# A change to a kernel

A Trainium2 kernel in raw Bass. Each change is traced through the code before it is run; then its result is given, and at the end why.

## The inputs

From the reference program:

~~~python
kernel_name = 'mk_macaron_d1_jaxref_r4_948a5a'
_drawn_inputs = setup_inputs
def setup_inputs(seed: int=0):
    np.random.seed(seed)
    _w = jnp.asarray
    def _L0_attn_setup():
        import jax, jax.numpy as jnp
        import numpy as np
        B, T, D, K = (4, 512, 512, 4)
        LN_EPS = 1e-05
        def _gated_scan(lam, z):
            b, t, d = z.shape
            k = lam.shape[0]
            a = jnp.broadcast_to(lam.astype(z.dtype), (b, t, d, k))
            zb = jnp.broadcast_to(z[..., None], (b, t, d, k))
            def combine(c1, c2):
                a1, b1 = c1
                a2, b2 = c2
                return (a1 * a2, b2 + a2 * b1)
            _, m = jax.lax.associative_scan(combine, (a, zb), axis=1)
            return m
        key = jax.random.key(seed)
        k_x, k_w = jax.random.split(key, 2)
        x = jax.random.normal(k_x, (B, T, D), dtype=jnp.float32)
        W = jax.random.normal(k_w, (D, D), dtype=jnp.float32) / np.sqrt(D)
        lam0 = jnp.asarray([0.999, 0.99, 0.9, 0.999], dtype=jnp.float32)
        lam_logit = jnp.log(lam0 / (1.0 - lam0))
        eta = jnp.asarray([1.0, 1.0, 1.0, 0.1], dtype=jnp.float32)
        gamma = jnp.ones((D,), dtype=jnp.float32)
        beta = jnp.zeros((D,), dtype=jnp.float32)
        return {'x': x, 'W': W, 'lam_logit': lam_logit, 'eta': eta, 'gamma': gamma, 'beta': beta}
    _L0_attn_in = _L0_attn_setup()
    def _L0_ffn_setup():
        import jax, jax.numpy as jnp
        import numpy as np
        DIM_IN = 512
        DIM_HIDDEN = 2048
        key = jax.random.key(seed)
        k_x, k_g, k_u, k_d = jax.random.split(key, 4)
        s_in = 1.0 / np.sqrt(DIM_IN)
        s_hid = 1.0 / np.sqrt(DIM_HIDDEN)
        x = jax.random.normal(k_x, (4, 512, DIM_IN), dtype=jnp.float32)
        w_gate = jax.random.uniform(k_g, (DIM_HIDDEN, DIM_IN), jnp.float32, -s_in, s_in)
        w_up = jax.random.uniform(k_u, (DIM_HIDDEN, DIM_IN), jnp.float32, -s_in, s_in)
        w_down = jax.random.uniform(k_d, (DIM_IN, DIM_HIDDEN), jnp.float32, -s_hid, s_hid)
        return {'x': x, 'w_gate': w_gate, 'w_up': w_up, 'w_down': w_down}
    _L0_ffn_in = _L0_ffn_setup()
    _d = {'L0_attn_x': _L0_attn_in['x'], 'L0_attn_W': _L0_attn_in['W'], 'L0_attn_lam_logit': _L0_attn_in['lam_logit'], 'L0_attn_eta': _L0_attn_in['eta'], 'L0_attn_gamma': _L0_attn_in['gamma'], 'L0_attn_beta': _L0_attn_in['beta'], 'L0_ffn_w_gate': _L0_ffn_in['w_gate'], 'L0_ffn_w_up': _L0_ffn_in['w_up'], 'L0_ffn_w_down': _L0_ffn_in['w_down']}
    _x0 = _d['L0_attn_x']
    _d['L0_attn_x'] = jax.random.normal(jax.random.fold_in(jax.random.key(seed), 1), (4, 512, 512), dtype=_x0.dtype)
    del _x0
    return _d
def setup_inputs(seed=0):
    import zlib
    import numpy as np
    out = dict(_drawn_inputs(seed))
    spreads = {'L0_attn_gamma': (1.0, 0.2), 'L0_attn_beta': (0.0, 0.1)}
    factors = {}
    for name, (base, spread) in spreads.items():
        noise = np.random.default_rng([zlib.crc32(name.encode()), seed]).standard_normal(out[name].shape)
        drawn = base * np.exp(spread * noise) if base else spread * noise
        out[name] = jnp.asarray(drawn.astype(out[name].dtype))
    for name, factor in factors.items():
        out[name] = (out[name] * factor).astype(out[name].dtype)
    return out
~~~

## The kernel

This version passes the check below. Parts that the changes do not touch are left out, as marked.

~~~python
from contextlib import ExitStack
import concourse.bass as bass
from concourse import mybir
F32 = mybir.dt.float32
F32R = mybir.dt.float32r
ALU = mybir.AluOpType
ACT = mybir.ActivationFunctionType
P = 128
# ... lines 9 to 14 stand in the diff
    K = lam_logit_in.shape[0]
    DT = D // P
    ST = tokens // P
    W = DT * P
    HALF = W // 2
    PH = 4
# ... lines 21 to 26 stand in the diff
            return ctx.enter_context(nc.sbuf_tensor(name, shape, dt))
        def sem(name):
            return ctx.enter_context(nc.semaphore(name))
        with nc.sbuf_tensor("xt_front", [P, 5, 4, tokens], F32), \
# ... lines 31 to 42 stand in the diff
        h_t = sb("h_t", [P, DT, tokens])
        gb = sb("gb", [P, 2, D])
        zw = sb("zw", [P, 2, W], F32R)
        ident = sb("ident", [P, P])
        lam = sb("lam", [P, K])
        lam_tmp = sb("lam_tmp", [P, 2, K])
# ... lines 49 to 64 left out
        dn_raw = gb
# ... lines 66 to 73 left out
            return k - 1
# ... lines 75 to 81 stand in the diff
            return ctx.enter_context(nc.psum_tensor(name, [P, 512], F32))
        ps_a, ps_b, ps_c = bank("ps_a"), bank("ps_b"), bank("ps_c")
# ... lines 84 to 89 stand in the diff
        def chain_bank(si):
            return ps_d[0] if si == 1 else ps_b if si % 2 else ps_a
        def p2_bank(si):
            return ps_d[1] if si == 1 else ps_a if si % 2 else ps_b
        def p5_bank(si):
            return ps_d[2] if si == 1 else ps_c
# ... lines 96 to 122 left out
        def sg(name):
            return tmp[:, {"11": 0, "12": 1, "21": 2, "22": 3}[name], :]
        def p1s(si):
            return hid1[:, 13 + si, :] if si < 2 else tmp[:, 4, :]
        def u2s(si):
            return tmp[:, 5 + si % 2, :]
# ... lines 129 to 134 stand in the diff
        def raw(l, half):
            return tmp[:, 4 * l + 2 * half:4 * l + 2 * half + 2, :]
        x_raw = {B11: raw(0, 0), B21: raw(0, 1), B22: raw(1, 1), T2: hid1[:, 0:2, :], T1: hid1[:, 2:4, :],
                 T3: hid1[:, 4:6, :], T4: hid1[:, 6:8, :]}
        b12 = raw(1, 0)
        def parts(k, op):
            if k == 0:
                return (T2, T3, T1, T4).index(op) + 1
            return 4 + 7 * (k - 1) + op + 1
        def first_part(r, part):
            op = 5 * (r // 4)
            return xt[:, op:op + 2, part, :, r % 4 * P:(r % 4 + 1) * P]
        def a21_part(u, part):
# ... lines 148 to 153 stand in the diff
            return hid1[:, (6 if j < 4 else 14) + k % 2, :]
        def zw_raw(j):
            return hid1[:, 12 + j % 2, :]
# ... lines 157 to 160 left out
        dn_raw_arrived = [sem(f"dn_raw_arrived{u}") for u in range(2)]
# ... lines 162 to 168 left out
        dn_stored = [sem(f"dn_stored{u}") for u in range(DN)]
        zw_stored = sem("zw_stored")
        items_stored = [sem(f"items_stored{u}") for u in range(2)]
        gua_loaded = [sem(f"gua_loaded{u}") for u in range(2)]
# ... lines 173 to 178 stand in the diff
        const_set = sem("const_set")
# ... lines 180 to 188 left out
        p1_done, p2_done, p3_done = sem("p1_done"), sem("p2_done"), sem("p3_done")
        p4_done, p5_done, p6_done, p7_done = sem("p4_done"), sem("p5_done"), sem("p6_done"), sem("p7_done")
# ... lines 191 to 196 stand in the diff
        silu_loaded = sem("silu_loaded")
# ... lines 198 to 208 left out
        xhi_ready = sem("xhi_ready")
# ... lines 210 to 215 stand in the diff
        lo0_ready = sem("lo0_ready")
        d1lo_ready = sem("d1lo_ready")
        zlo_ready = sem("zlo_ready")
        xlo_ready = sem("xlo_ready")
# ... lines 220 to 225 stand in the diff
        post_mv_done, post_ve_done = sem("post_mv_done"), sem("post_ve_done")
# ... lines 227 to 239 left out
        def wait(eng, semaphore, n):
            if n > 0:
                eng.wait_ge(semaphore, n)
        def dn_loads(n):
            return len(range(16 + (n - 16) % DN, n + 1, DN))
        block = ctx.enter_context(nc.Block())
        @block.sync
        def _(sp):
            x_v = x_in.rearrange("b (s p) d -> b p s d", p=P)
            out_v = out.rearrange("b (s p) d -> b p s d", p=P)
            def load_x_unit(r):
                sp.dma_start(x_tok[:, r, :], x_v[r // ST, :, r % ST, :]).then_inc(x_unit[r], 16)
            def load_stage(k):
# ... lines 253 to 259 left out
                elif k > 4:
                    last = 16 if k == 17 else k - 2
                    sp.wait_ge(gua_lo, made(last))
                    sp.wait_ge(gub_lo, made(last))
# ... lines 264 to 266 left out
                sp.dma_start(stage[u][:, 0:8:6, :],
                             w_ffn_in[2 * q + 1, :, base:base + W].rearrange("p (a n) -> p a n", a=2)
# ... lines 269 to 274 stand in the diff
                wait(sp, zw_lo, j - 1)
# ... lines 276 to 284 left out
            def keep_item(k, item):
# ... lines 286 to 289 left out
                sp.dma_start(gu_kept[k % SETS, :, item], gu[:, k % 2, item, :, :].bitcast(F32)
# ... lines 291 to 297 stand in the diff
            def fetch_a(g):
                sp.wait_ge(p7_done, upto(g - 2))
                sp.dma_start(gu[:, g % 2, 0:4, :, :].bitcast(F32), gu_kept[g % SETS, :, 0:4]
                             ).then_inc(gua_loaded[g % 2], 16)
            def fetch_b(g):
                sp.wait_ge(p3_done, upto(g - 2))
# ... lines 304 to 313 stand in the diff
                if j == 0:
# ... lines 315 to 326 left out
            def store_unit(b, q):
                sp.dma_start(out_v[b, :, q, :], x_tok[:, b * ST + q, :]).then_inc(out_stored, 16)
            def store_tile(b):
                sp.dma_start(out_v[b], x_tok[:, b * ST:(b + 1) * ST, :]).then_inc(out_stored, 16)
# ... lines 331 to 340 left out
            for k in range(2, SETS):
# ... lines 342 to 358 left out
                if k == 4:
                    sp.dma_start(x_tok[:, 8:12, :], x_v[2]).then_inc(x_late[0], 16)
# ... lines 361 to 363 left out
                if 6 <= k < 10:
# ... lines 365 to 376 stand in the diff
            sp.wait_ge(dn_stored[3], 16 * 4)
            fetch_dn(19)
            for n in range(16 + DN, 32 + DN):
                fetch_dn(n)
# ... lines 381 to 389 left out
            for p in range(1, PH):
                for si in range(SETS):
# ... lines 392 to 399 left out
                    if si == 1:
# ... lines 401 to 405 left out
# ... lines 406 to 417 stand in the diff
                    if p in (1, 2) and m < 0:
                        load_back(p, 0, m + 4)
                    if p in (1, 2) and 4 <= m < 8:
# ... lines 421 to 436 stand in the diff
# ... lines 437 to 439 left out
                elif si == 2:
                    act.wait_ge(t_step, 4 * p + 3)
                elif si % 2:
                    act.wait_ge(c11_done, upto(g - 1))
# ... lines 444 to 472 left out
            def silu_of(g, name):
# ... lines 474 to 483 left out
                if name == "21":
                    if q > 0:
                        act.wait_ge(lo0_ready, 16 * p + 2 * q)
                    if p == 0 and q == 1:
                        act.wait_ge(t_step, 4)
                    elif q == 0:
                        act.wait_ge(t_step, 4 * p + 4)
                        act.wait_ge(xlo_ready, parts(p, B21))
                    act.wait_ge(p4_done, upto(g))
# ... lines 493 to 500 stand in the diff
                act.wait_ge(sums_ready, made(k))
                if k < 4:
                    act.wait_ge(plain_done, 6 if k == 2 else 8)
                else:
                    act.wait_ge(p7_done, upto(k - 2))
                    act.wait_ge(gua_stored[k % 2], (k - 2) // 2 * 16)
                act.copy(gu[:, k % 2, 0:4, 0, :], stage[place(k)][:, 1:5, :]).then_inc(gua_hi, 1)
# ... lines 508 to 531 left out
            def first_silu(name):
                act.wait_ge(plain_done, {"11": 1, "21": 2, "12": 5, "22": 6}[name])
                ps = {"11": ps_a, "21": ps_b, "12": ps_c, "22": aux}[name]
                done = {"11": silu11, "21": silu21, "12": silu12, "22": silu22}[name]
                act.activation(first_sg(name), ps[:, :], ACT.Silu).then_inc(done, 1)
            def dn_hi_of(h):
# ... lines 538 to 544 stand in the diff
                act.copy(zw[:, 0, :], zw_raw(j)).then_inc(zw_hi, 1)
            def place_z_first(p, q0, q1):
                if q0 == 12:
# ... lines 548 to 550 left out
                    wait(act, zlo_ready, 8 * (p - 1))
# ... lines 552 to 591 left out
            def hi_x(k, op):
# ... lines 593 to 596 left out
                if op in (T2, T3, T1, T4):
                    act.wait_ge(t_step, 4 * k + {T1: 1, T2: 2, T3: 3, T4: 4}[op])
                if op in (T4, B22) and k > 0:
                    act.wait_ge(second_placed, 12 * k)
                if op == T4 and k == 0:
                    act.wait_ge(plain_done, 8)
# ... lines 603 to 614 stand in the diff
            for r in (1, 3, 5, 7):
                act.dma_start(x_tok[:, r, :], x_v[r // ST, :, r % ST, :]).then_inc(x_unit[r], 16)
# ... lines 617 to 671 left out
            for p in range(PH):
# ... lines 673 to 675 left out
                for si in range(2, SETS):
# ... lines 677 to 699 left out
                    if not up:
                        silu_of(g, "22")
# ... lines 702 to 707 stand in the diff
                            act.wait_ge(lam_arrived, 16)
# ... lines 709 to 716 left out
                    if beside and si == 11:
# ... lines 718 to 723 stand in the diff
                d1_hi(p, 2)
                for m in range(16):
                    if m + 3 < 16:
                        d1_hi(p, m + 3)
                    if p < PH - 1:
# ... lines 729 to 750 left out
        def _(pool):
            def sums(k):
# ... lines 753 to 755 left out
                pool.tensor_tensor(w[:, 5, :], w[:, 0, :], w[:, 6, :], ALU.add).then_inc(sum_step, 1)
                pool.tensor_tensor(w[:, 3, :], w[:, 2, :], w[:, 0, :], ALU.subtract).then_inc(sum_step, 1)
                pool.wait_ge(sum_step, 3 * (k - 2) + 1)
# ... lines 759 to 764 stand in the diff
                pool.tensor_tensor(lnx_rstd[:, r], lnx_ve[:, r], minus_half[:, 0:r.stop - r.start],
                                   ALU.pow).then_inc(lnx_rstd_done, 1)
            def place_second(k):
                pool.wait_ge(x_blocks_turned, 8 * k)
                pool.wait_ge(lo0_ready, 16 * k)
                pool.wait_ge(lnx_rstd_done, 4 * k + 4)
                for q in range(12):
                    wait(pool, second_placed, 12 * (k - 1) + q)
# ... lines 773 to 806 left out
            for k in range(2, SETS + 1):
# ... lines 808 to 813 stand in the diff
            rstd_x(1, 2)
# ... lines 815 to 839 left out
        def _(dve):
# ... lines 841 to 852 left out
            def c12(g):
                si = g % SETS
                dve.wait_ge(u2_copied, upto(g))
                dve.wait_ge(p3_done, upto(g))
                dst = u2s(si) if si % 2 else sg("12")
                dve.tensor_tensor(dst, u2s(si), p5_bank(si)[:, :], ALU.add).then_inc(c12_done, 1)
            def gated11(g):
                p, q = g // SETS, g % SETS // 2
# ... lines 861 to 867 stand in the diff
# ... lines 868 to 870 left out
                dve.tensor_tensor(hid1[:, 2 * q + 1, :], u3s(g % SETS), sg("22"), ALU.mult).then_inc(hid1_done, 1)
            def gated12(g):
                p, q = g // SETS, g % SETS // 2
                dve.wait_ge(c12_done, upto(g))
                dve.wait_ge(silu12, 8 * p + q + 1)
                dve.tensor_tensor(hid1[:, 2 * q, :], u2s(g % SETS), sg("12"), ALU.mult).then_inc(hid1_done, 1)
            def gated21(g):
# ... lines 878 to 884 stand in the diff
                dve.wait_ge(hi0_ready, 16 * p + 2 * q + odd + 1)
                v = hid0_sum(g, odd)
                dve.tensor_tensor(hid0[:, odd, 1, :], v, hid0[:, odd, 0, :].bitcast(F32), ALU.subtract
                                  ).then_inc(lo0_ready, 1)
            def gu_lo_a(k):
                dve.wait_ge(gua_hi, made(k))
                dve.tensor_tensor(gu[:, k % 2, 0:4, 1, :], stage[place(k)][:, 1:5, :],
                                  gu[:, k % 2, 0:4, 0, :].bitcast(F32), ALU.subtract).then_inc(gua_lo, 1)
# ... lines 893 to 913 left out
            def first_gated(name):
                dve.wait_ge({"11": silu11, "21": silu21, "12": silu12, "22": silu22}[name], 1)
                dve.wait_ge(plain_done, {"11": 3, "21": 4, "12": 7, "22": 8}[name])
                if name in ("12", "22"):
                    dve.wait_ge(t_step, 4)
                    dve.wait_ge(xlo_ready, parts(0, T2))
                ps = {"11": ps_d[0], "21": ps_d[1], "12": ps_d[2], "22": ps_d[3]}[name]
                dst = {"11": first_sg("11"), "21": first_sg("21"), "12": hid1[:, 0, :], "22": hid1[:, 1, :]}[name]
                done = {"11": hid11_done, "21": hid21_done, "12": hid1_done, "22": hid1_done}[name]
# ... lines 923 to 930 stand in the diff
# ... lines 931 to 1101 left out
                    stats_x(1, si - 9)
# ... lines 1103 to 1108 stand in the diff
# ... lines 1109 to 1116 left out
            def before_c12(p, si):
# ... lines 1118 to 1123 stand in the diff
                    if si == 3:
# ... lines 1125 to 1173 left out
            def one_set(p, si):
# ... lines 1175 to 1182 left out
                if up:
                    lo0(g, 0)
# ... lines 1185 to 1194 stand in the diff
                dve.wait_ge(lam_steps, 1)
                dve.reciprocal(lam[:, :], lam_tmp[:, 0, :]).then_inc(lam_steps, 1)
                dve.wait_ge(lam_steps, 2)
            def window(p):
# ... lines 1199 to 1289 left out
            for p in range(PH):
                if p > 0:
                    first_quad(p)
                for si in range(2, SETS):
# ... lines 1294 to 1300 stand in the diff
                pe.matmul(dst, a_hi, b_hi, start=start, stop=False, skip_group_check=chained)
                pe.matmul(dst, a_hi, b_lo, start=False, stop=False, skip_group_check=chained)
                return pe.matmul(dst, a_lo, b_hi, start=False, stop=stop, skip_group_check=chained)
            def six(dst, g, item, op, start):
                for k in range(2):
                    a = slice(k * P, (k + 1) * P)
                    last = three(dst[:, :], gu[:, g % 2, item, 0, a], gu[:, g % 2, item, 1, a],
# ... lines 1308 to 1376 left out
            def prod3(g):
                operand(g, B22)
                pe.wait_ge(c22_done, upto(g))
                six(p5_bank(g % SETS), g, S4, B22, False).then_inc(p3_done, 1)
            def down_ready(n):
                if n < HT:
                    pe.wait_ge(dn_lo, n + 1)
                else:
                    pe.wait_ge(dn_loaded[n % DN], 16 * dn_loads(n))
# ... lines 1386 to 1393 stand in the diff
                if h == 0:
                    pe.wait_ge(hid21_done, 8 * p + 1)
                    if p == 0:
                        pe.wait_ge(hid11_done, 1)
                    else:
                        pe.wait_ge(c11_done, upto(16 * p + 1))
                down0(p, h, 0)
                down0(p, h, 1)
            def down0_end(p, h):
                if h == 0:
                    if p == 0:
                        pe.wait_ge(hid1_done, 2)
                    else:
                        pe.wait_ge(c12_done, upto(16 * p + 1))
                down0(p, h, 2)
                down0(p, h, 3).then_inc(d_done, 1)
            def down1(p, m):
# ... lines 1411 to 1414 left out
                for q in range(ST):
                    if m == 0:
                        if q == 0:
                            pe.wait_ge(c11_done, upto(16 * p + 15))
                        if q == 1:
                            pe.wait_ge(hid21_done, 8 * p + 8)
                        if q == 2:
                            pe.wait_ge(c12_done, upto(16 * p + 15))
# ... lines 1423 to 1433 stand in the diff
            def plain_part(dst, u, row, col, w_part, x_part, c=slice(0, tokens)):
                for j in range(2):
                    w = a21_part(u, w_part) if row == 1 and j == 0 else gu[:, u, (A11, A12, None, A22)[2 * row + j],
                                                                           w_part, :]
                    x = xt[:, 5 * col + j, x_part, :, :]
                    for k in range(2):
                        last = pe.matmul(dst[:, c], w[:, k * P:(k + 1) * P], x[:, k, c],
# ... lines 1441 to 1443 left out
            def plain_first():
# ... lines 1445 to 1452 left out
                for h, c in enumerate(halves):
                    pe.wait_ge(first_lo, 2 * h + 2)
                    last = plain_part(ps_a, 0, 0, 0, 0, 1, c)
# ... lines 1456 to 1466 left out
            def turn_x(r):
# ... lines 1468 to 1479 left out
                ps, row = turn_bank(r), row_x(0, r)
                for c in range(DT):
                    last = pe.transpose(ps[:, c * P:(c + 1) * P], row[:, c * P:(c + 1) * P], ident[:, :])
                last.then_inc(turned_x, 1)
            def mix(p, s):
# ... lines 1485 to 1492 left out
                for k in range(DT):
                    last = three(by_tile(aux), zx[:, 0, k, a], zx[:, 1, k, a], zw_chunk(p, k, 0),
# ... lines 1495 to 1548 left out
            for p in range(PH):
                if p > 0:
                    first_quad(p)
                for si in range(2, SETS):
                    g = SETS * p + si
                    prod1(g)
# ... lines 1555 to 1572 stand in the diff
    from concourse.bass_utils import run_bass_kernel_spmd
# ... lines 1574 to 1598 left out
~~~

## The check

Each version is built for the chip and then run in the instruction-level simulator with its race detector on. The run must end, and the outputs must be finite and agree with the reference within bounds. A version can fail by a data race, a semaphore race, a deadlock, NaN or inf, wrong values, a read of memory that it has not written, or a refusal by the build. The simulator fills memory that was never written with NaN and refuses most reads of bytes that still belong to an earlier tile. The race detector takes semaphore waits and drains, with what follows from them, as order. Queue order serves between TensorE's matmuls and transposes, except in the row-tile case below; on another engine it does not order a compute instruction's write after an earlier compute instruction's read, whatever the distance. It also counts as data races, when nothing orders them, two engines on one PSUM bank and 32-partition quadrant, reads included; two matmuls from different row tiles of one tiling mode into one bank and quadrant; and two Pool instructions in which different Q7 cores both read or both write the same 16 partitions, the cores being counted from each operand's start partition. A wait on an engine's compute instruction covers its earlier compute instructions. Most reads of SBUF or PSUM bytes last written under another tensor's name are refused, padding included.

## Change 1, to the kernel above

~~~diff
--- before.py
+++ after.py
@@ -9,6 +9,7 @@
 EPS = 1e-5
 S2, A11, S3, A12, S1, A22, S4 = range(7)
 B11, B21, T2, T3, T1, T4, B22 = range(7)
+Q5, Q6, Q3, Q7, Q4 = range(5)
 def macaron_kernel(nc, x_in, w_ffn_in, w_scan_in, lam_logit_in, eta_in, gamma_in, beta_in, out):
     tiles, tokens, D = x_in.shape
     HT = w_ffn_in.shape[0]
@@ -21,6 +22,10 @@
     SETS = 16
     WARM = 18
     DN = 4
+    PAIRS = HT // 2
+    LAST = PH - 1
+    SEG = 32 * LAST
+    STAGES = (B11, B21, T2, T3, T1, T4, B22)
     assert tokens == 512 and D == 512 and DT == ST == 4 and HT == 16 and tiles == 4 and K == 4
     with ExitStack() as ctx:
         def sb(name, shape, dt=F32):
@@ -31,12 +36,14 @@
                 nc.sbuf_tensor("x_turn", [P, 2 * ST, tokens], F32) as x_turn:
             pass
         xt = sb("xt", [P, 7, 2, 2, tokens], F32R)
+        with nc.sbuf_tensor("zx_rows", [P, 2 * DT, tokens], F32) as zx_rows:
+            pass
         zx = sb("zx", [P, 2, DT, tokens], F32R)
         hid1 = sb("hid1", [P, HT, tokens])
         hid0 = sb("hid0", [P, 2, 2, tokens], F32R)
         tmp = sb("tmp", [P, 8, tokens])
         gu = sb("gu", [P, 2, 7, 2, HALF], F32R)
-        dn = sb("dn", [P, DN, 2, D], F32R)
+        dn = sb("dn", [P, DN, 2, 2, HALF], F32R)
         with nc.sbuf_tensor("zw_rows", [P, tiles * ST, D], F32R) as zw_rows:
             pass
         x_tok = sb("x_tok", [P, tiles * ST, D])
@@ -75,7 +82,8 @@
         def upto(g):
             return g - 1
         gu_kept = nc.dram_tensor("gu_kept", [SETS, P, 7, 2, HALF], F32).ap()
-        dn_kept = nc.dram_tensor("dn_kept", [HT, P, 2, D], F32).ap()
+        dn_kept = nc.dram_tensor("dn_kept", [HT, P, 2, 2, HALF], F32).ap()
+        t_kept = nc.dram_tensor("t_kept", [PAIRS, P, 4, 2, HALF], F32).ap()
         zw_kept = nc.dram_tensor("zw_kept", [DT, P, 2, W], F32).ap()
         x_kept = nc.dram_tensor("x_kept", [2 * ST, P, D], F32).ap()
         def bank(name):
@@ -84,6 +92,7 @@
         ps_d = [bank(f"ps_d{q}") for q in range(ST)]
         aux = bank("aux")
         d1_ps = [ps_a, ps_b, ps_c, aux]
+        x_ps, y_ps, z_ps = [ps_d[0], ps_d[1]], [ps_d[2], ps_d[3]], [aux, ps_a]
         first_turn_ps = [ps_d[0], ps_d[1], ps_d[2], ps_d[3], ps_a, ps_b, ps_d[2], ps_d[3]]
         def by_tile(ps):
             return ps[:, :].rearrange("p (c n) -> p c n", c=DT)
@@ -129,6 +138,8 @@
         def u3s(si):
             return hid1[:, 15, :] if si == 1 else tmp[:, 7, :]
         def hid0_sum(g, odd):
+            if g >= SETS * LAST:
+                return first_row(g % SETS // 2, odd)
             if g < 2:
                 return first_sg("21") if odd else first_sg("11")
             return sg("21") if odd else p1s(g % SETS)
@@ -148,6 +159,27 @@
             return zx[:, part, 2, u * HALF:(u + 1) * HALF]
         def first_sg(name):
             return hid1[:, {"11": 8, "21": 9, "12": 10, "22": 11}[name], :]
+        def by_half(row):
+            return row.rearrange("p (a n) -> p a n", a=2)
+        def t_raw(j):
+            r = 4 * (j % 2)
+            return zx_rows[:, r:r + 2, :].rearrange("p r (a n) -> p (r a) n", a=2)
+        def t_part(part):
+            return zx[:, part, 2:4, :].rearrange("p r (a n) -> p (r a) n", a=2)
+        def first_rows(i, odd):
+            if i == 0:
+                return h_t[:, 2 * odd:2 * odd + 2, :]
+            if i == 1:
+                return zw[:, :, :].bitcast(F32) if odd else gb[:, :, :]
+            r = 4 * odd + 2 * (i - 2)
+            return x_tok[:, r:r + 2, :]
+        def first_row(q, odd):
+            return first_rows(q // 2, odd)[:, q % 2, :]
+        def stage_rows(w, i):
+            return {Q5: hid1[:, 4 * i:4 * i + 3:2, :], Q6: zx_rows[:, 2 * i:2 * i + 2, :], Q3: first_rows(i, 1),
+                    Q7: first_rows(i, 0), Q4: hid1[:, 4 * i + 1:4 * i + 4:2, :]}[w]
+        def stage_op(n):
+            return STAGES[n % len(STAGES)]
         def row_x(k, r):
             return hid1[:, 8 + r if k == 0 else r % 2, :]
         def scan_row(j, k):
@@ -173,6 +205,7 @@
         gub_loaded = [sem(f"gub_loaded{u}") for u in range(2)]
         dn_loaded = [sem(f"dn_loaded{u}") for u in range(DN)]
         zw_loaded = sem("zw_loaded")
+        t_stored = sem("t_stored")
         x_stored = sem("x_stored")
         x_back = [sem(f"x_back{b}") for b in range(2)]
         out_stored = sem("out_stored")
@@ -191,6 +224,9 @@
         plain_done = sem("plain_done")
         d_done = sem("d_done")
         d1_last = sem("d1_last")
+        first_done = sem("first_done")
+        batch_done = sem("batch_done")
+        bank_done = sem("bank_done")
         turned_x = sem("turned_x")
         z_done = sem("z_done")
         exp_done = sem("exp_done")
@@ -210,6 +246,9 @@
         gua_hi, gub_hi = sem("gua_hi"), sem("gub_hi")
         dn_hi = sem("dn_hi")
         zw_hi = sem("zw_hi")
+        t_hi = sem("t_hi")
+        stage_hi = sem("stage_hi")
+        t_sums = sem("t_sums")
         lam_steps = sem("lam_steps")
         c11_done, c22_done, c12_done = sem("c11_done"), sem("c22_done"), sem("c12_done")
         hid11_done, hid21_done, hid1_done = sem("hid11_done"), sem("hid21_done"), sem("hid1_done")
@@ -220,6 +259,10 @@
         gua_lo, gub_lo = sem("gua_lo"), sem("gub_lo")
         dn_lo = sem("dn_lo")
         zw_lo = sem("zw_lo")
+        t_lo = sem("t_lo")
+        s_step = sem("s_step")
+        stage_lo = sem("stage_lo")
+        block_added = sem("block_added")
         y0_added, y1_added = sem("y0_added"), sem("y1_added")
         lnx_mv_done, lnx_ve_done = sem("lnx_mv_done"), sem("lnx_ve_done")
         lnz_mv_done, lnz_ve_done = sem("lnz_mv_done"), sem("lnz_ve_done")
@@ -269,6 +312,7 @@
                              ).then_inc(odd_arrived[u], 16)
             def load_dn_raw(h):
                 wait(sp, dn_lo, h - 1)
+                wait(sp, t_sums, 4 * (h // 2))
                 sp.dma_start(dn_raw[:, h % 2, :], w_ffn_in[h, :, 2 * W:2 * W + D]
                              ).then_inc(dn_raw_arrived[h % 2], 16)
             def load_zw_raw(j):
@@ -291,7 +335,11 @@
                              ).then_inc(items_stored[k % 2], 16)
             def keep_dn(h):
                 sp.wait_ge(dn_lo, h + 1)
-                sp.dma_start(dn_kept[h], dn[:, h % DN, :, :].bitcast(F32)).then_inc(dn_stored[h % DN], 16)
+                sp.dma_start(dn_kept[h], dn[:, h % DN, :, :, :].bitcast(F32)).then_inc(dn_stored[h % DN], 16)
+            def keep_t(j):
+                sp.wait_ge(t_lo, j + 1)
+                for part in range(2):
+                    sp.dma_start(t_kept[j, :, :, part], t_part(part).bitcast(F32)).then_inc(t_stored, 16)
             def keep_zw(j):
                 sp.wait_ge(zw_lo, j + 1)
                 sp.dma_start(zw_kept[j], zw[:, :, :].bitcast(F32)).then_inc(zw_stored, 16)
@@ -304,10 +352,27 @@
                 sp.dma_start(gu[:, g % 2, 4:7, :, :].bitcast(F32), gu_kept[g % SETS, :, 4:7]
                              ).then_inc(gub_loaded[g % 2], 16)
             def fetch_dn(n):
-                if n >= 32 * PH:
-                    return
-                sp.wait_ge(d_done, n - DN + 1)
-                sp.dma_start(dn[:, n % DN, :, :].bitcast(F32), dn_kept[n % HT]).then_inc(dn_loaded[n % DN], 16)
+                if n < SEG + DN:
+                    sp.wait_ge(d_done, n - DN + 1)
+                elif n < SEG + PAIRS + DN:
+                    sp.wait_ge(first_done, 2 * (n - SEG - DN + 1))
+                else:
+                    sp.wait_ge(batch_done, n - SEG - PAIRS - DN + 1)
+                if n < SEG:
+                    kept = dn_kept[n % HT]
+                elif n < SEG + PAIRS:
+                    q = n - SEG
+                    kept = dn_kept[2 * q:2 * q + 2, :, 0].rearrange("h p t n -> p h t n")
+                else:
+                    w, i = divmod(n - SEG - PAIRS, 4)
+                    if n == SEG + PAIRS:
+                        sp.wait_ge(t_stored, 32 * PAIRS)
+                    if w == Q3:
+                        kept = dn_kept[4 * i + 1:4 * i + 4:2, :, 1].rearrange("h p t n -> p h t n")
+                    else:
+                        c = {Q5: 0, Q7: 1, Q6: 2, Q4: 3}[w]
+                        kept = t_kept[2 * i:2 * i + 2, :, c].rearrange("j p t n -> p j t n")
+                sp.dma_start(dn[:, n % DN, :, :, :].bitcast(F32), kept).then_inc(dn_loaded[n % DN], 16)
             def fetch_zw(p, j):
                 if j == 0 and p == 1:
                     sp.wait_ge(zw_stored, 16 * DT)
@@ -365,12 +430,16 @@
                     keep_zw(k - 6)
                     if k < 8:
                         load_zw_raw(k - 4)
+                if k >= 4 and k % 2 == 0:
+                    keep_t(k // 2 - 2)
+            keep_t(6)
             sp.wait_ge(dn_stored[0], 16 * 4)
             fetch_dn(16)
             sp.dma_start(x_tok[:, 12:16, :], x_v[3]).then_inc(x_late[1], 16)
             sp.wait_ge(dn_stored[1], 16 * 4)
             fetch_dn(17)
             keep_dn(15)
+            keep_t(7)
             sp.wait_ge(dn_stored[2], 16 * 4)
             fetch_dn(18)
             load_stage(17)
@@ -406,12 +475,17 @@
                         continue
                     if g + 2 < SETS * PH:
                         fetch_a(g + 2)
-                    fetch_dn(32 * p + si - 2 + DN)
+                    if p < LAST:
+                        fetch_dn(32 * p + si - 2 + DN)
+                    elif si > 2 and si % 2:
+                        fetch_dn(SEG + si // 2 - 1 + DN)
                     if g + 2 < SETS * PH:
                         fetch_b(g + 2)
                     if beside and si == 15:
                         load_back(p, 0, 0)
                         load_back(p, 0, 1)
+                if p == LAST:
+                    break
                 for n in range(32 * p + 14, 32 * p + 32):
                     fetch_dn(n + DN)
                     m = n - 32 * p - 16
@@ -421,16 +495,23 @@
                         load_back(p, 1, m - 4)
                     if p == 1 and 8 <= m < 12:
                         keep_x(m - 4)
-                    if p == 2 and m in (8, 10, 12, 14) or p == 3 and m in (4, 6, 8, 10):
+                    if p == 2 and m in (8, 10, 12, 14):
                         sp.wait_ge(y0_added, 4 * p + 4)
-                        store_unit(2 * (p - 2), (m - (8 if p == 2 else 4)) // 2)
+                        store_unit(0, (m - 8) // 2)
                 if p == 2:
                     sp.wait_ge(y1_added, 4 * p + 4)
                     store_tile(1)
-            for q in range(ST):
-                sp.wait_ge(y1_added, 4 * (PH - 1) + q + 1)
-                sp.dma_start(out_v[3, :, q, :], x_tok[:, 3 * ST + q, :]).then_inc(out_stored, 16)
-            sp.wait_ge(out_stored, 16 * 13)
+            for n in range(SEG + PAIRS + DN - 1, SEG + PAIRS + 20):
+                fetch_dn(n)
+            sp.wait_ge(block_added, 10)
+            store_tile(2)
+            sp.wait_ge(block_added, 12)
+            sp.dma_start(out_v[3, :, :, HALF:D], x_tok[:, 12:16, HALF:D]).then_inc(out_stored, 16)
+            for b in range(2):
+                sp.wait_ge(block_added, 13 + b)
+                sp.dma_start(out_v[3, :, 2 * b:2 * b + 2, 0:HALF], x_tok[:, 12 + 2 * b:14 + 2 * b, 0:HALF]
+                             ).then_inc(out_stored, 16)
+            sp.wait_ge(out_stored, 16 * 9)
         @block.scalar
         def _(act):
             def copy_p1(g):
@@ -493,8 +574,11 @@
                     act.activation(sg("21"), chain_bank(g % SETS)[:, :], ACT.Silu).then_inc(silu21, 1)
             def hi0(g, odd):
                 p, q = g // SETS, g % SETS // 2
-                n = 32 * p + 2 * (q - 1) + odd if q else 32 * (p - 1) + 14 + odd
-                wait(act, d_done, n + 1)
+                if p == LAST and q:
+                    act.wait_ge(first_done, 2 * (q - 1) + odd + 1)
+                else:
+                    n = 32 * p + 2 * (q - 1) + odd if q else 32 * (p - 1) + 14 + odd
+                    wait(act, d_done, n + 1)
                 act.wait_ge(hid21_done if odd else hid11_done, 8 * p + q + 1)
                 act.copy(hid0[:, odd, 0, :], hid0_sum(g, odd)).then_inc(hi0_ready, 1)
             def gu_hi_a(k):
@@ -538,7 +622,13 @@
                 act.wait_ge(dn_raw_arrived[h % 2], 16 * (h // 2 + 1))
                 wait(act, d_done, h - DN + 1)
                 wait(act, dn_stored[h % DN], 16 * (h // DN))
-                act.copy(dn[:, h % DN, 0, :], dn_raw[:, h % 2, :]).then_inc(dn_hi, 1)
+                act.copy(dn[:, h % DN, :, 0, :], by_half(dn_raw[:, h % 2, :])).then_inc(dn_hi, 1)
+            def t_hi_of(j):
+                act.wait_ge(t_sums, 4 * j + 4)
+                if j == 0:
+                    act.wait_ge(plain_done, 8)
+                wait(act, t_stored, 32 * j)
+                act.copy(t_part(0), t_raw(j)).then_inc(t_hi, 1)
             def zw_hi_of(j):
                 act.wait_ge(zw_raw_arrived[j % 2], 16 * (j // 2 + 1))
                 wait(act, zw_stored, 16 * j)
@@ -603,12 +693,24 @@
                 act.copy(xt[:, op, 0, :, :], x_raw[op]).then_inc(xhi_ready, 1)
             def d1_hi(p, m):
                 wait(act, d_done, 32 * p + 16 + m - 4 + 1 if m >= 4 else 32 * p)
-                if m < 4 and p == 0:
-                    act.wait_ge(plain_done, 8)
+                if m < 2 and p == 0:
+                    act.wait_ge(t_lo, PAIRS)
+                if 2 <= m < 4 and p == 0:
+                    act.wait_ge(t_stored, 32 * PAIRS)
                 if m < 4 and p in (1, 2):
                     act.wait_ge(z_done, 8 * p)
                 act.wait_ge(hid1_done, 16 * p + 2 * (m // 2) + 2)
                 act.copy(zx[:, 0, m % 4, :], hid1[:, m, :]).then_inc(d1hi_ready, 1)
+            def stage_hi_of(n):
+                w, i = divmod(n, 4)
+                if n < len(STAGES):
+                    done = {B11: p1_done, B21: p2_done, T2: p6_done, T3: p7_done, T1: p5_done, T4: p4_done,
+                            B22: p3_done}[stage_op(n)]
+                    act.wait_ge(done, upto(SETS * PH - 1))
+                else:
+                    act.wait_ge(batch_done, n - len(STAGES) + 1)
+                act.wait_ge(s_step, 4 * (2 * i + 1) + (2 if w == Q5 else 4))
+                act.copy(xt[:, stage_op(n), 0, :, :], stage_rows(w, i)).then_inc(stage_hi, 1)
             def load_silu():
                 act.activation(post_ve[:, :], minus_half[:, 0:2], ACT.Silu).then_inc(silu_loaded, 1)
             x_v = x_in.rearrange("b (s p) d -> b p s d", p=P)
@@ -702,6 +804,10 @@
                         silu_of(g, "21")
                     if p == 0:
                         dn_hi_of(si)
+                        if si % 2 == 0:
+                            t_hi_of(si // 2 - 1)
+                        if si == 15:
+                            t_hi_of(7)
                         if 5 <= si < 9:
                             zw_hi_of(si - 5)
                         if si == 11:
@@ -718,6 +824,12 @@
                         for j in (4, 5, 6):
                             hi_total(p, j)
                 g = SETS * p + SETS - 1
+                if p == LAST:
+                    stage_hi_of(0)
+                    hi0(g, 1)
+                    for n in range(1, 20):
+                        stage_hi_of(n)
+                    break
                 d1_hi(p, 0)
                 hi0(g, 1)
                 d1_hi(p, 1)
@@ -759,6 +871,19 @@
                 pool.tensor_tensor(w[:, 1, :], w[:, 5, :], w[:, 2, :], ALU.subtract).then_inc(sum_step, 1)
                 pool.wait_ge(sum_step, 3 * (k - 2) + 3)
                 pool.tensor_tensor(w[:, 7, :], w[:, 4, :], w[:, 1, :], ALU.subtract).then_inc(sums_ready, 1)
+            def t_sums_of(j):
+                even, odd = dn_raw[:, 0, :], dn_raw[:, 1, :]
+                b11, b12, b21, b22 = even[:, 0:HALF], even[:, HALF:D], odd[:, 0:HALF], odd[:, HALF:D]
+                t = t_raw(j)
+                pool.wait_ge(dn_raw_arrived[0], 16 * (j + 1))
+                pool.wait_ge(dn_raw_arrived[1], 16 * (j + 1))
+                wait(pool, t_lo, j - 1)
+                pool.tensor_tensor(t[:, 0, :], b12, b11, ALU.subtract).then_inc(t_sums, 1)
+                pool.tensor_tensor(t[:, 1, :], b22, b12, ALU.subtract).then_inc(t_sums, 1)
+                pool.wait_ge(t_sums, 4 * j + 1)
+                pool.tensor_tensor(t[:, 2, :], b22, t[:, 0, :], ALU.subtract).then_inc(t_sums, 1)
+                pool.wait_ge(t_sums, 4 * j + 3)
+                pool.tensor_tensor(t[:, 3, :], b21, t[:, 2, :], ALU.subtract).then_inc(t_sums, 1)
             def rstd_x(k, c):
                 pool.wait_ge(lnx_ve_done, 4 * k + c + 1)
                 r = units_of(k, c)
@@ -808,6 +933,8 @@
                 if k == 4:
                     pool.wait_ge(xlo_ready, parts(0, T4))
                 sums(k)
+                if k % 2 == 0 and k <= SETS:
+                    t_sums_of(k // 2 - 1)
                 if k == 11:
                     rstd_x(1, 0)
                     rstd_x(1, 1)
@@ -861,7 +988,9 @@
                 v = p1s(g % SETS)
                 dve.wait_ge(c11_done, upto(g))
                 dve.wait_ge(silu11, 8 * p + q + 1)
-                dve.tensor_tensor(v, v, sg("11"), ALU.mult).then_inc(hid11_done, 1)
+                if p == LAST and q == PAIRS // 2:
+                    dve.wait_ge(out_stored, 16 * 5)
+                dve.tensor_tensor(hid0_sum(g, 0), v, sg("11"), ALU.mult).then_inc(hid11_done, 1)
             def gated22(g):
                 p, q = g // SETS, g % SETS // 2
                 dve.wait_ge(c22_done, upto(g))
@@ -878,7 +1007,7 @@
                 p, q = g // SETS, g % SETS // 2
                 dve.wait_ge(silu21, 8 * p + q + 1)
                 dve.wait_ge(p4_done, upto(g))
-                dve.tensor_tensor(sg("21"), sg("21"), chain_bank(g % SETS)[:, :], ALU.mult
+                dve.tensor_tensor(hid0_sum(g, 1), sg("21"), chain_bank(g % SETS)[:, :], ALU.mult
                                   ).then_inc(hid21_done, 1)
             def lo0(g, odd):
                 p, q = g // SETS, g % SETS // 2
@@ -923,8 +1052,37 @@
                 dve.tensor_tensor(dst, first_sg(name), ps[:, :], ALU.mult).then_inc(done, 1)
             def dn_lo_of(h):
                 dve.wait_ge(dn_hi, h + 1)
-                dve.tensor_tensor(dn[:, h % DN, 1, :], dn_raw[:, h % 2, :], dn[:, h % DN, 0, :].bitcast(F32),
-                                  ALU.subtract).then_inc(dn_lo, 1)
+                dve.tensor_tensor(dn[:, h % DN, :, 1, :], by_half(dn_raw[:, h % 2, :]),
+                                  dn[:, h % DN, :, 0, :].bitcast(F32), ALU.subtract).then_inc(dn_lo, 1)
+            def t_lo_of(j):
+                dve.wait_ge(t_hi, j + 1)
+                dve.tensor_tensor(t_part(1), t_raw(j), t_part(0).bitcast(F32), ALU.subtract).then_inc(t_lo, 1)
+            def s_of(q):
+                tile1_even, tile1_odd = hid1[:, 2 * q, :], hid1[:, 2 * q + 1, :]
+                s3, s4, s2 = first_row(q, 0), first_row(q, 1), zx_rows[:, q, :]
+                dve.wait_ge(hid1_done, 16 * LAST + 2 * q + 2)
+                dve.wait_ge(lo0_ready, 16 * LAST + 2 * q + 2)
+                dve.tensor_tensor(s3, first_row(q, 0), tile1_even, ALU.subtract).then_inc(s_step, 1)
+                dve.tensor_tensor(tile1_even, tile1_even, tile1_odd, ALU.add).then_inc(s_step, 1)
+                dve.wait_ge(s_step, 4 * q + 1)
+                dve.tensor_tensor(s2, tile1_odd, s3, ALU.subtract).then_inc(s_step, 1)
+                dve.wait_ge(s_step, 4 * q + 3)
+                dve.tensor_tensor(s4, first_row(q, 1), s2, ALU.subtract).then_inc(s_step, 1)
+            def stage_lo_of(n):
+                w, i = divmod(n, 4)
+                dve.wait_ge(stage_hi, n + 1)
+                dve.tensor_tensor(xt[:, stage_op(n), 1, :, :], stage_rows(w, i),
+                                  xt[:, stage_op(n), 0, :, :].bitcast(F32), ALU.subtract).then_inc(stage_lo, 1)
+            def add_block(banks, b, tile, half, semaphore, n):
+                dve.wait_ge(semaphore, n)
+                x = x_tok[:, 4 * tile + 2 * b:4 * tile + 2 * b + 2, half * HALF:(half + 1) * HALF]
+                dve.scalar_tensor_tensor(x, by_half(banks[b][:, :]), 0.5, x, ALU.mult, ALU.add
+                                         ).then_inc(block_added, 1)
+            def add_product(w):
+                banks, tile, half = {Q5: (z_ps, 3, 1), Q6: (x_ps, 2, 1), Q3: (z_ps, 2, 1), Q7: (x_ps, 3, 1),
+                                     Q4: (x_ps, 3, 0)}[w]
+                add_block(banks, 0, tile, half, bank_done, w + 1)
+                add_block(banks, 1, tile, half, batch_done, 4 * w + 4)
             def zw_lo_of(j):
                 dve.wait_ge(zw_hi, j + 1)
                 dve.tensor_tensor(zw[:, 1, :], zw_raw(j), zw[:, 0, :].bitcast(F32), ALU.subtract
@@ -1103,6 +1261,8 @@
             def after_c11(p, si):
                 if p == 0:
                     gu_lo_a(si + 1)
+                if p == LAST and si % 2 == 0:
+                    s_of(si // 2 - 1)
                 if p in (1, 2):
                     if si in (2, 3, 6):
                         scan_begin(p, {2: 0, 3: 1, 6: 3}[si])
@@ -1118,6 +1278,10 @@
                 if p == 0:
                     gu_lo_b(si + 1)
                     dn_lo_of(si)
+                    if si % 2 == 0:
+                        t_lo_of(si // 2 - 1)
+                    if si == 15:
+                        t_lo_of(7)
                     if 5 <= si < 9:
                         zw_lo_of(si - 5)
                 if p in (1, 2):
@@ -1185,10 +1349,14 @@
                     gated22(g)
                     gated21(g)
                 before_c12(p, si)
+                if p == LAST and si == SETS - 1:
+                    lo0(g, 1)
+                    stage_lo_of(0)
                 c12(g)
                 if up:
                     gated12(g)
-                    lo0(g, 1)
+                    if p < LAST or si < SETS - 1:
+                        lo0(g, 1)
             def decays():
                 dve.wait_ge(exp_done, 1)
                 dve.tensor_scalar(lam_tmp[:, 0, :], lam_tmp[:, 1, :], 1.0, None, ALU.add).then_inc(lam_steps, 1)
@@ -1294,7 +1462,22 @@
                     one_set(p, si)
                     if p == 0 and si == 13:
                         decays()
-                window(p)
+                if p < LAST:
+                    window(p)
+            stage_lo_of(1)
+            s_of(PAIRS - 1)
+            stage_lo_of(2)
+            for b in range(2):
+                add_block(x_ps, b, 2, 0, first_done, 2 * PAIRS - 1)
+            stage_lo_of(3)
+            for b in range(2):
+                add_block(y_ps, b, 2, 0, first_done, 2 * PAIRS)
+            stage_lo_of(4)
+            for n in range(5, 20):
+                stage_lo_of(n)
+                if n % 4 == 1:
+                    add_product(n // 4 - 1)
+            add_product(Q4)
         @block.tensor
         def _(pe):
             def three(dst, a_hi, a_lo, b_hi, b_lo, start, stop, chained=False):
@@ -1386,8 +1569,8 @@
             def down0(p, h, q):
                 a = slice(q * P, (q + 1) * P)
                 s = (32 * p + h) % DN
-                return three(ps_d[q][:, :], hid0[:, h % 2, 0, a], hid0[:, h % 2, 1, a], dn[:, s, 0, :],
-                             dn[:, s, 1, :], h == 0, h == HT - 1)
+                return three(by_half(ps_d[q][:, :]), hid0[:, h % 2, 0, a], hid0[:, h % 2, 1, a], dn[:, s, :, 0, :],
+                             dn[:, s, :, 1, :], h == 0, h == HT - 1)
             def down0_begin(p, h):
                 down_ready(32 * p + h)
                 pe.wait_ge(lo0_ready, 16 * p + h + 1)
@@ -1423,11 +1606,51 @@
                         if q == 3 and p in (1, 2):
                             pe.wait_ge(h_free, 8 * p)
                     a = slice(q * P, (q + 1) * P)
-                    last = three(d1_ps[q][:, :], zx[:, 0, m % 4, a], zx[:, 1, m % 4, a], dn[:, s, 0, :],
-                                 dn[:, s, 1, :], m == 0, m == HT - 1)
+                    last = three(by_half(d1_ps[q][:, :]), zx[:, 0, m % 4, a], zx[:, 1, m % 4, a], dn[:, s, :, 0, :],
+                                 dn[:, s, :, 1, :], m == 0, m == HT - 1)
                     if m == HT - 1 and q < ST - 1:
                         last.then_inc(d1_last, 1)
                 last.then_inc(d_done, 1)
+            def unit_half(banks, t):
+                return banks[t // 2][:, t % 2 * HALF:(t % 2 + 1) * HALF]
+            def first_block(q, odd):
+                n = SEG + q
+                if odd == 0:
+                    pe.wait_ge(dn_loaded[n % DN], 16 * dn_loads(n))
+                pe.wait_ge(lo0_ready, 16 * LAST + 2 * q + odd + 1)
+                if q == 0 and odd == 0:
+                    pe.wait_ge(hid21_done, 8 * LAST + 1)
+                    pe.wait_ge(c11_done, upto(SETS * LAST + 1))
+                if q == 0 and odd == 1:
+                    pe.wait_ge(c12_done, upto(SETS * LAST + 1))
+                for t in range(ST):
+                    a = slice(t * P, (t + 1) * P)
+                    last = three(unit_half(y_ps if odd else x_ps, t), hid0[:, odd, 0, a], hid0[:, odd, 1, a],
+                                 dn[:, n % DN, odd, 0, :], dn[:, n % DN, odd, 1, :], q == 0 and t % 2 == 0,
+                                 q == PAIRS - 1, True)
+                last.then_inc(first_done, 1)
+            def batch(w, i):
+                m = 4 * w + i
+                n = SEG + PAIRS + m
+                banks = z_ps if w in (Q5, Q3) else x_ps
+                pe.wait_ge(dn_loaded[n % DN], 16 * dn_loads(n))
+                pe.wait_ge(stage_lo, m + 1)
+                if i == 0 and w == Q5:
+                    pe.wait_ge(y1_added, 4 * LAST)
+                    pe.wait_ge(c11_done, upto(SETS * PH - 1))
+                if i == 0 and w != Q5:
+                    pe.wait_ge(block_added, {Q6: 2, Q3: 6, Q7: 8, Q4: 12}[w])
+                op = stage_op(m)
+                for b in range(2):
+                    for k in range(2):
+                        for t in (2 * b, 2 * b + 1):
+                            a = slice(t * P, (t + 1) * P)
+                            last = three(unit_half(banks, t), xt[:, op, 0, k, a], xt[:, op, 1, k, a],
+                                         dn[:, n % DN, k, 0, :], dn[:, n % DN, k, 1, :],
+                                         w == Q5 and i == k == 0 and t % 2 == 0, i == 3 and k == 1, True)
+                    if b == 0 and i == 3:
+                        last.then_inc(bank_done, 1)
+                last.then_inc(batch_done, 1)
             def keep_warm(n):
                 for _ in range(n):
                     pe.matmul(ps_b[:, 0:P], ident[:, :], ident[:, :], start=True, stop=True)
@@ -1555,18 +1778,29 @@
                     prod2(g)
                     beside_set(p, si, "p2")
                     prod6(g)
-                    down0_begin(p, si - 2)
+                    if p < LAST:
+                        down0_begin(p, si - 2)
+                    else:
+                        first_block((si - 2) // 2, si % 2)
                     prod7(g)
                     prod5(g)
                     prod4(g)
                     beside_set(p, si, "p4")
-                    down0_end(p, si - 2)
+                    if p < LAST:
+                        down0_end(p, si - 2)
                     prod3(g)
+                if p == LAST:
+                    break
                 for h in (14, 15):
                     down0_begin(p, h)
                     down0_end(p, h)
                 for m in range(HT):
                     down1(p, m)
+            for odd in range(2):
+                first_block(PAIRS - 1, odd)
+            for w in (Q5, Q6, Q3, Q7, Q4):
+                for i in range(4):
+                    batch(w, i)
 def kernel(**inputs):
     import numpy as np
     import concourse.bacc as bacc
~~~

### Trace

1. The diff, hunk by hunk.
- Constants `Q5..Q4`, `PAIRS = 8`, `LAST = 3`, `SEG = 96`, `STAGES`.
- SBUF: `zx_rows` aliases `zx`; `dn` is reshaped to `[P, DN, 2, 2, HALF]` at equal size.
- DRAM: `dn_kept` reshaped, `t_kept` added. PSUM: `x_ps`, `y_ps`, `z_ps` name existing banks in pairs.
- Helpers: `hid0_sum` for the last tile pair, `t_raw`, `t_part`, `first_rows`, `stage_rows`.
- Semaphores: `t_stored`, `first_done`, `batch_done`, `bank_done`, `t_hi`, `stage_hi`, `t_sums`, `t_lo`, `s_step`, `stage_lo`, `block_added`.
- SP: the `load_dn_raw` wait, `keep_t`, three-way `fetch_dn`, new final stores.
- ACT: `hi0`, `t_hi_of`, the `d1_hi` waits, `stage_hi_of`.
- Pool: `t_sums_of`.
- DVE: gated destinations, `t_lo_of`, `s_of`, `stage_lo_of`, `add_block`, reordered last set.
- PE: reshaped down operands, `first_block`, `batch`.

2. Shapes. `t_part` takes two 512-wide rows and views them as 4 × 256, matching `t_kept[j, :, :, part]`. `dn_kept[2q:2q+2, :, 0]` rearranges to [P, 2, 2, 256], the slot shape. The moving operand `dn[:, s, :, 0, :]` is 2 × 256 = 512 columns and its output `by_half(...)` is one bank of 512 fp32. These close.

3. T sums in tile pair 0. Could Pool overwrite `t_raw` early? `t_raw(j)` uses rows 0-1 or 4-5. `wait(pool, t_lo, j - 1)` means `t_lo_of(j-2)` has finished, and it followed `t_hi_of(j-2)`. At j = 2 rows 0-1 are free after `t_lo` 1.
The RAW pairs are waited: `t[:, 2]` reads `t[:, 0]` after `4 * j + 1`, and `t[:, 3]` reads `t[:, 2]` after `4 * j + 3`. No op in this helper overwrites something an earlier one in the same call reads.
The single `t_part` is guarded by `wait(act, t_stored, 32 * j)`, with two DMAs of 16 per pair. `dn_raw` is guarded by `wait(sp, t_sums, 4 * (h // 2))`; for h = 2 and 3 this is 4, after all four sums of j = 0. Closed. The SP lines that place `load_dn_raw` are left out, so its full issue order cannot be traced.

4. Alias `zx_rows`/`zx`. In tile pair 0 the sums are written and read under `zx_rows`, and the parts under `zx`, on other rows. In the last pair `s2` is written as `zx_rows[:, q, :]` and read by `stage_rows(Q6)` under that name. Could PE still be reading `zx` from `down1(2, 15)`? `s_of(0)` comes after products of pair 3, which PE issues after `down1`, and a wait on those covers the earlier matmuls. Closed.

5. Rows of `first_rows`. For q = 4, `x_tok` row 0 is written by `gated11`, after `dve.wait_ge(out_stored, 16 * 5)`. Stores before that are four `store_unit` and one `store_tile(1)`, making 5 × 16 = 80. The later stores wait on `block_added`, which follows, so the count is unambiguous. The final total is 5 + 1 + 1 + 2 = 9, agreeing with `16 * 9`. Closed.

6. `s_of`, first trip q = 0, issued at p = 3, si = 2. It waits `hid1_done` for 50 and `lo0_ready` for 50. Then:
- op 1: `dve.tensor_tensor(s3, first_row(q, 0), tile1_even, ALU.subtract)`, reads `hid1[:, 0, :]`, increments `s_step` to 1.
- op 2: `dve.tensor_tensor(tile1_even, tile1_even, tile1_odd, ALU.add)`, writes `hid1[:, 0, :]`, increments to 2.
- `dve.wait_ge(s_step, 4 * q + 1)`, then op 3 writes `s2` from `tile1_odd` and `s3`.
- `dve.wait_ge(s_step, 4 * q + 3)`, then op 4 writes `s4`.
Is op 2's write ordered after op 1's read of the same 512 fp32 per partition? The wait for `4 * q + 1` stands after op 2, so it holds only op 3. Nothing stands between op 1 and op 2. Both are on VectorE, where the check does not accept queue order for a write after an earlier read. The Trainium skill's VectorE page likewise says the per-op DRAIN is not a data-visibility fence, though its measurements there are of reads after writes. The pair is unordered.

7. Might another wait supply the edge? The two waits at the head precede op 1 and concern older work. Op 2's inputs impose none, and an increment on op 1 orders nothing until something waits on it. The same two instructions run for q = 3 (rows 6 and 7) and q = 7 (rows 14 and 15), so it recurs eight times on every schedule. The suspicion stands.

8. Other accesses of `s_of`. `s3` overwrites `first_row(q, 0)`, read by ACT in `hi0` and DVE in `lo0`; the `lo0_ready` wait for `16 * LAST + 2 * q + 2` covers both. `s4` overwrites `first_row(q, 1)` under the same wait. `s4` reads `s2` after count 3, and op 3 reads `s3` after count 1. Only op 1 against op 2 is open.

9. Staging order. `stage_hi_of(0)` waits `s_step` for 4 + 2 = 6, op 2 of q = 1. For n = 3 the need is 4 × 7 + 2 = 30, reached in `s_of(7)`, which DVE issues after `stage_lo_of(1)`. ACT's `hi0(63, 1)` waits `first_done` for 14; PE issues `first_block(6, 1)` in set 15 on `lo0_ready` 62, which is earlier. No cycle appears in the printed lines.

10. PSUM accumulation. In `first_block`, `start` is set only for q = 0 and t even. By the Trainium skill's PSUM page that clears the whole bank's bits in the written quadrants, so the odd half first overwrites and then accumulates. `batch` Q5 starts `z_ps` the same way; Q6 adds onto `x_ps` after `block_added` 2, and Q3 onto `z_ps` after 6. The DVE additions order the reads: for the first bank after `bank_done`, for the second after `batch_done`. Closed.

11. Weighing. Shapes, the T pipeline, store counts and PSUM flags close. The certain fault is in `s_of`: op 2 overwrites `tile1_even` in place with no wait on op 1, which reads it. The values may well come out right, but the race detector is on, and the pair is met at set 2 of the last pass, before the new tail runs. The forecast is a data race on `hid1[:, 0, :]`.

Verdict before the run: it fails with a data race (chance of passing: 8 in 100).

### Result

The version failed with a data race.

~~~text
RaceCondition: Single-core race (core 0)
READ(x_tok) without proper synchronization with prior op WRITE(x_tok) which is DVE instruction #1033, but this READ is only synchronized with DVE instructions through #1030.
Prior Instruction I-5454 : DVE TensorScalarPtr wait:S[first_done]>=15 out=[dt.float32@x_tok_set+4096:[[8192, 128], [512, 2], [1, 256]]] in=[dt.float32@ps_d0_set:[[512, 128], [1, 512]], 0.5, dt.float32@x_tok_set+4096:[[8192, 128], [512, 2], [1, 256]]] op0=AluOpType.mult reverse0=False op1=AluOpType.add reverse1=False apply_transpose=False is_tensor_scalar_addr=False is_scalar_tensor_tensor=True is_tensor_tensor_scan=False negate_second_output=False  update:S[block_added]++1
Current Instruction I-5460 : DVE TensorScalarPtr wait:S[first_done]>=16 out=[dt.float32@x_tok_set+4096:[[8192, 128], [512, 2], [1, 256]]] in=[dt.float32@ps_d2_set:[[512, 128], [1, 512]], 0.5, dt.float32@x_tok_set+4096:[[8192, 128], [512, 2], [1, 256]]] op0=AluOpType.mult reverse0=False op1=AluOpType.add reverse1=False apply_transpose=False is_tensor_scalar_addr=False is_scalar_tensor_tensor=True is_tensor_tensor_scan=False negate_second_output=False  update:S[block_added]++1
~~~

## Trying a fix

The message names two DVE additions to the same half rows, `x_tok` offset 4096, tile 2. I-5454 adds `ps_d0` after `first_done` 15; I-5460 adds `ps_d2` after `first_done` 16. The change's tail runs `add_block(x_ps, b, 2, 0, ...)` and then `add_block(y_ps, b, 2, 0, ...)`. The first write is #1033, but the second read is ordered only through #1030. PE raises `first_done` without waiting for `block_added`, and `stage_lo_of(3)` waits for ACT, whose `s_step` need precedes the additions. A wait for `block_added` 2 before the second loop covers both halves. The later repeated regions, Q6/Q3 and Q5/Q7, are ordered through `stage_lo` and PE. Step 6's pair is not what the message names; it also lacks a wait on VectorE, so its existing wait moves up.

~~~diff
--- before.py
+++ after.py
@@ -1064,6 +1064,6 @@
                 dve.wait_ge(lo0_ready, 16 * LAST + 2 * q + 2)
                 dve.tensor_tensor(s3, first_row(q, 0), tile1_even, ALU.subtract).then_inc(s_step, 1)
+                dve.wait_ge(s_step, 4 * q + 1)
                 dve.tensor_tensor(tile1_even, tile1_even, tile1_odd, ALU.add).then_inc(s_step, 1)
-                dve.wait_ge(s_step, 4 * q + 1)
                 dve.tensor_tensor(s2, tile1_odd, s3, ALU.subtract).then_inc(s_step, 1)
                 dve.wait_ge(s_step, 4 * q + 3)
@@ -1471,4 +1471,5 @@
                 add_block(x_ps, b, 2, 0, first_done, 2 * PAIRS - 1)
             stage_lo_of(3)
+            dve.wait_ge(block_added, 2)
             for b in range(2):
                 add_block(y_ps, b, 2, 0, first_done, 2 * PAIRS)
~~~

The two `x_ps` additions are the first increments of `block_added`, so count 2 proves both writes before either `y_ps` read. They precede the wait in the queue, so no cycle arises. In `s_of` the moved wait is met by op 1 and still holds op 3; all counts stay the same. No space is added. The remaining risk is a fault in the later products or final stores, which the first stop may have hidden. Chance of passing: 82 in 100.

The patched version passed the check.

The pass confirms that the wait for `block_added` 2 cures the reported fault; the patched version was not run on a chip. The `s_of` hunk was not tested alone, and the failing run had already gone past all eight calls without a report on them, so it adds order that the message did not ask for. Nothing of the change is undone.

## Why change 1 failed

The deciding rule is the check's: a VectorE read of bytes that an earlier VectorE instruction wrote needs a semaphore wait or a drain that orders it after the write, and queue order is not enough. `add_block` reads `x` as well as writing it, so each addition to a block depends on the previous one. Before the change the last pass ended in `window(3)`, whose lines are left out, so what kept its additions apart can only be guessed.

On a chip harm is unlikely (not run): the Trainium skill's VectorE page reports stale same-engine reads, but says that one intervening VectorE operation removes them, and `stage_lo_of(3)` with another addition lies between.

The trace in hindsight. The verdict, a data race, was right, but it was reached by a wrong cause: step 11's "The forecast is a data race on `hid1[:, 0, :]`" names the wrong tensor. Step 11's "The certain fault is in `s_of`" is not borne out: all eight calls stand before the additions that the message names, and the failing run reported none of them. Why the check did not report that write after read is not shown by the printed lines.

Steps 6 to 8 looked only at `s_of`. Step 10 asked only about PSUM; its "Closed" missed that successive additions share `x_tok` blocks, where `first_done` orders PE against DVE but not DVE against DVE.

The counts in steps 5 and 9 recount correctly: 80, 9, 6, 30, 14 and 62. Step 3 noted that the placement of `load_dn_raw` is left out.

To carry over. When a change accumulates several products into the same SBUF block by in-place VectorE additions, check that each later addition is ordered after the earlier addition, by its semaphore, by a chain of waits that leads back to it or by a drain, and not only after the matmul that feeds it.
